# A change to a kernel

A Trainium2 kernel in Tile. Each change is traced through the code before it is run; then its result is given, and at the end why.

## The inputs

From the reference program:

~~~python
kernel_name = 'mk_gnn_resnorm_d1_gnn_768_125b85'
~~~

The reference program's inputs, by name, type and shape:

~~~text
x: float32 [10000, 768]
src: int32 [170000]
dst: int32 [170000]
L0_gnn_W1: float32 [768, 1024]
L0_gnn_a_src1: float32 [4, 256]
L0_gnn_a_dst1: float32 [4, 256]
L0_gnn_b1: float32 [1024]
L0_gnn_g1: float32 [1024]
L0_gnn_be1: float32 [1024]
L0_gnn_Wr1: float32 [768, 1024]
L0_gnn_br1: float32 [1024]
L0_gnn_W2: float32 [1024, 768]
L0_gnn_a_src2: float32 [1, 768]
L0_gnn_a_dst2: float32 [1, 768]
L0_gnn_b2: float32 [768]
L0_gnn_g2: float32 [768]
L0_gnn_be2: float32 [768]
L0_gnn_Wr2: float32 [1024, 768]
L0_gnn_br2: float32 [768]
~~~

## The kernel

This version passes the check below. Parts that the changes do not touch are left out, as marked.

~~~python
import itertools
import math
from contextlib import ExitStack, contextmanager
import concourse.bass as bass
import concourse.tile as tile
from concourse import mybir
from concourse._compat import with_exitstack
from concourse.bass import ds
from concourse.masks import make_identity
F32 = mybir.dt.float32
I32 = mybir.dt.int32
AF = mybir.ActivationFunctionType
OP = mybir.AluOpType
AX = mybir.AxisListType
P = 128
BANK = 512
BIG = 1.0e30
SLOPE = 0.2
EPS = 1e-5
NO_NODE = 1 << 20
DEGREES = 64
LISTS = 4
G = 4
RING1 = 28
RING2 = 40
LEAD = 3
ON_PE1 = 2
ON_PE = 3
def chunk_counts(n_edges):
    used = n_edges // P + 1
    return used, -(-used // P) * P + G
def slot_counts(n_nodes, n_edges):
    rate = max(n_edges / n_nodes - 1.0, 0.1)
    tails, term, below = [], math.exp(-rate), 0.0
    for k in range(DEGREES):
        below += term
        tails.append(max(n_nodes * (1.0 - below), 0.0))
        term *= rate / (k + 1)
    counts = []
    for t in range(-(-n_nodes // P)):
        room = t * P if t else 0.002
        k = next((k for k, m in enumerate(tails)
                  if m + 4.0 * math.sqrt(m * (1.0 - m / n_nodes)) * (t > 0) <= room), DEGREES - 3)
        counts.append(min(k + 1, DEGREES - 2))
    return counts
@with_exitstack
def gnn_kernel(ctx, tc, x, x_cols, src, dst, src_col, dst_col, W1, a_src1, a_dst1, b1, g1, be1, Wr1, br1,
# ... lines 48 to 52 left out
    C1, C2 = H1 * DH1, H2 * DH2
    R1, R2 = C1 + 2 * H1, C2 + 2 * H2
    NT = -(-N // P)
    NP = NT * P
    NCH = src_col.shape[1]
    NA = dst.shape[0] // (P * P)
    CAPS = slot_counts(N, n_edges)
    SLOTS = [c + 1 for c in CAPS]
    FIRST = [sum(SLOTS[:t]) for t in range(NT)]
    PSUM = bass.MemoryType.PSUM
    K0, K1 = D0 // P, C1 // P
    dram = ctx.enter_context(tc.tile_pool(name="dram", bufs=1, space=bass.MemoryType.DRAM))
    table1 = dram.tile([NP + 1, R1], F32, name="table1")
    table2 = dram.tile([NP + 1, R2], F32, name="table2")
    res2 = dram.tile([NP, C2], F32, name="res2")
    h1_d = dram.tile([NT, P, C1], F32, name="h1_d")
    shift = dram.tile([1, C2], F32, name="shift")
    order_d = [dram.tile([NP, 4], I32, name=f"order{i}_d") for i in range(LISTS)]
    consts = ctx.enter_context(tc.tile_pool(name="consts", bufs=1))
    ps_big = ctx.enter_context(tc.tile_pool(name="ps_big", bufs=2, space=PSUM))
    ps_tr = None
    @contextmanager
    def psum_for_transposes():
        nonlocal ps_tr
        with tc.tile_pool(name="ps_tr", bufs=2, space=PSUM) as ps_tr:
            yield
    ident = consts.tile([P, P], F32, name="ident")
    make_identity(nc, ident)
    node = consts.tile([P, P], F32, name="node")
    nc.gpsimd.iota(node, pattern=[[1, P]], base=0, channel_multiplier=0,
                   allow_small_or_imprecise_dtypes=True)
    eps = consts.tile([P, 1], F32, name="eps")
    nc.vector.memset(eps, EPS)
    slots = consts.tile([P, FIRST[-1] + SLOTS[-1]], I32, name="slots")
    order = consts.tile([P, NT], I32, name="order")
    fits = consts.tile([1, 1], I32, name="fits")
    lift = consts.tile([P, 1], F32, name="lift")
    def spread(pool, v, name):
        n = v.shape[-1] if len(v.shape) == 1 else v.shape[0] * v.shape[1]
        b = pool.tile([P, n], F32, name=name)
        nc.scalar.dma_start(b, bass.AP(tensor=v.tensor, offset=v.offset, ap=[[0, P], [1, n]]))
        return b
    def weights(pool, w, name, more=0):
        k, n = w.shape
        s = pool.tile([P, k // P, n + more], F32, name=name)
        nc.sync.dma_start(s[:, :, :n], w.rearrange("(k p) n -> p k n", p=P))
        return s
    def transposed(pool, a, n, name):
        k = n // P
        aT = pool.tile([P, k, P], F32, name=name)
        for j in range(0, k, BANK // P):
            m = min(BANK // P, k - j)
            p = ps_tr.tile([P, BANK // P, P], F32, name="tr")
            for i in range(m):
                nc.tensor.transpose(p[:, i, :], a[:, (j + i) * P:(j + i + 1) * P], ident)
            nc.scalar.copy(aT[:, j:j + m, :], p[:, :m, :])
        return aT
    def product(aT, w, n):
        k = w.shape[1]
        p = ps_big.tile([P, 2 * BANK], F32, name="big")
        for c in range(0, n, BANK):
            e = min(n, c + BANK)
            for j in range(k):
                nc.tensor.matmul(p[:, c:e], aT[:, j, :], w[:, j, c:e], start=(j == 0), stop=(j == k - 1))
        return p
    def inverse_deviation(pool, a, n):
        k = -(-n // BANK)
        st = pool.tile([P, k, 6], F32, name="st")
        for j in range(k):
            nc.vector.bn_stats(st[:, j, :], a[:, j * (n // k):(j + 1) * (n // k)])
        mv = pool.tile([P, 2], F32, name="mv")
        nc.vector.bn_aggr(mv, st.rearrange("p k s -> p (k s)"))
        sd = pool.tile([P, 1], F32, name="sd")
        nc.scalar.activation(sd, mv[:, 1:2], AF.Sqrt, bias=eps)
        nc.vector.reciprocal(sd, sd)
        return mv[:, 0:1], sd
    def leaky(to, a):
        nc.vector.scalar_tensor_tensor(to, a, SLOPE, a, op0=OP.mult, op1=OP.max)
    def prepare():
        with tc.tile_pool(name="prep", bufs=1, side="right") as pool, \
                tc.tile_pool(name="prep2", bufs=2, side="right") as pool2:
            rows = pool.tile([P, NA, P], I32, name="rows")
            nc.sync.dma_start(rows, bass.AP(tensor=dst.tensor, offset=0, ap=[[P, P], [P * P, NA], [1, P]]))
            nxt = pool.tile([P, NA, P], I32, name="nxt")
            nc.sync.dma_start(nxt, bass.AP(tensor=dst.tensor, offset=1, ap=[[P, P], [P * P, NA], [1, P]]))
            info = pool.tile([P, NT, 4], I32, name="info")
            nc.vector.memset(info, 0)
            for d in order_d:
                nc.sync.dma_start(d.rearrange("(p j) f -> p (j f)", p=P), info.rearrange("p j f -> p (j f)"))
            fall = pool2.tile([P, NA * P], F32, name="less", bufs=1).rearrange("p (a e) -> p a e", e=P)
            nc.vector.tensor_tensor(fall, rows, nxt, op=OP.subtract)
            wrong = pool.tile([P, 3], F32, name="wrong")
            nc.vector.reduce_max(wrong[:, 0:1], fall.rearrange("p a e -> p (a e)"), axis=AX.X)
            last = pool.tile([P, NA], F32, name="last")
            nc.vector.tensor_copy(last, rows[:, :, P - 1])
            most = pool.tile([P, NA, P], F32, name="most")
            for a in range(NA):
                p = ps_tr.tile([P, BANK // P, P], F32, name="tr")
                nc.tensor.transpose(p[:, 0, :], last[:, a:a + 1].to_broadcast([P, P]), ident)
                nc.vector.tensor_copy(most[:, a, :], p[:, 0, :])
            NB = NT + 1
            ids = pool.tile([P, NB], F32, name="ids")
            nc.gpsimd.iota(ids, pattern=[[1, NB]], base=0, channel_multiplier=NT,
                           allow_small_or_imprecise_dtypes=True)
            whole = pool.tile([P, NB], F32, name="whole")
            rest = pool.tile([P, NB], F32, name="rest")
            at = pool.tile([P, NB], I32, name="at")
            W, STEP = 8, 3
            yield
            def remainder(j, m, chunk):
                below = pool2.tile([P, STEP, P], F32, name="below", bufs=1)
                nc.vector.tensor_tensor(below[:, :m], chunk[:, :m],
                                        ids[:, j:j + m, None].to_broadcast([P, m, P]), op=OP.is_lt)
                nc.vector.reduce_sum(rest[:, j:j + m], below[:, :m], axis=AX.X)
            asked = []
            for j in range(0, NB, STEP):
                m = min(STEP, NB - j)
                for i in range(j, j + m):
                    less = pool2.tile([P, NA * P], F32, name="less", bufs=1)
# ... lines 172 to 174 left out
                chunk = pool2.tile([P, STEP, P], I32, name="chunk")
                for i in range(m):
                    nc.gpsimd.indirect_dma_start(
                        out=chunk[:, i, :], out_offset=None, in_=dst.rearrange("(c e) o -> c (e o)", e=P),
                        in_offset=bass.IndirectOffsetOnAxis(ap=at[:, j + i:j + i + 1], axis=0))
                for r in asked:
                    remainder(*r)
# ... lines 182 to 185 left out
            first = pool.tile([P, NB], F32, name="first")
            nc.vector.scalar_tensor_tensor(first, whole, float(P), rest, op0=OP.mult, op1=OP.add)
            count = pool.tile([P, NT], F32, name="count")
            nc.vector.tensor_sub(count, first[:, 1:], first[:, :NT])
            nc.vector.reduce_max(wrong[:, 1:2], count, axis=AX.X)
            nc.vector.tensor_scalar_add(wrong[:, 1:2], wrong[:, 1:2], float(2 - DEGREES))
            D = DEGREES
            real = pool.tile([P, NT], F32, name="real")
            nc.vector.tensor_scalar(real, ids[:, :NT], float(N), None, op0=OP.is_lt)
            key = pool.tile([P, NT], F32, name="key")
            nc.vector.scalar_tensor_tensor(key, count, 1.0, real, op0=OP.add, op1=OP.mult)
            nc.vector.tensor_scalar(key, key, 0.0, float(D - 1), op0=OP.max, op1=OP.min)
            hot = pool.tile([P, NT, D], F32, name="hot")
            nc.vector.tensor_tensor(hot, key[:, :, None].to_broadcast([P, NT, D]),
                                    node[:, None, :D].to_broadcast([P, NT, D]), op=OP.is_equal)
            before = pool.tile([P, NT + 1, D], F32, name="before")
# ... lines 202 to 206 left out
            ones = pool.tile([P, P], F32, name="ones")
            nc.vector.memset(ones, 1.0)
            number = pool.tile([P, 1], F32, name="number")
            nc.gpsimd.iota(number, pattern=[[0, 1]], base=0, channel_multiplier=1,
                           allow_small_or_imprecise_dtypes=True)
            lower = pool.tile([P, P], F32, name="lower")
            nc.vector.tensor_scalar(lower, node, number, None, op0=OP.is_gt)
            yield
            p = ps_tr.tile([P, BANK // P, P], F32, name="tr")
            nc.tensor.matmul(p[:, 0, :D], ones, before[:, NT, :], start=True, stop=True)
            each = pool.tile([P, D], F32, name="each")
# ... lines 218 to 220 left out
            while s < D:
                more = pool.tile([P, D], F32, name=f"more{s}")
# ... lines 223 to 226 left out
            rank = pool.tile([P, NT], F32, name="rank")
            for j in range(0, NT, W):
                m = min(W, NT - j)
                p = ps_tr.tile([P, BANK // P, P], F32, name="tr").rearrange("p a b -> p (a b)")
                nc.tensor.matmul(p[:, :m * D], lower, hot[:, j:j + m, :], start=True, stop=False)
                nc.tensor.matmul(p[:, :m * D], ones, before[:, j:j + m, :], start=False, stop=True)
                place = pool2.tile([P, W, D], F32, name="place", bufs=1)
                nc.vector.tensor_tensor(place[:, :m], p[:, :m * D].rearrange("p (m d) -> p m d", d=D),
                                        base[:, None, :].to_broadcast([P, m, D]), op=OP.add)
                nc.vector.tensor_mul(place[:, :m], place[:, :m], hot[:, j:j + m, :])
                nc.vector.reduce_sum(rank[:, j:j + m], place[:, :m], axis=AX.X)
                if j // W % 2:
                    yield
            to = pool.tile([P, NT], I32, name="to")
            nc.vector.tensor_copy(to, rank)
            facts = pool.tile([P, NT, 4], I32, name="facts")
# ... lines 243 to 245 left out
            for j in range(NT):
                nc.gpsimd.indirect_dma_start(
                    out=order_d[j % LISTS][:, :], out_offset=bass.IndirectOffsetOnAxis(ap=to[:, j:j + 1], axis=0),
                    in_=facts[:, j, :], in_offset=None)
                if j % 10 == 9:
# ... lines 251 to 253 left out
            sorted_ = pool.tile([P, NT, 4], I32, name="sorted_")
            others = [pool.tile([P, NT, 4], I32, name=n) for n in ("rows", "nxt", "info")]
# ... lines 256 to 260 left out
            for other in others:
                nc.vector.tensor_add(sorted_, sorted_, other)
            nc.vector.tensor_copy(order, sorted_[:, :, 0])
            begin = pool.tile([P, NT], I32, name="begin")
            nc.vector.tensor_copy(begin, sorted_[:, :, 1])
            filled = pool.tile([P, NT], F32, name="filled")
            nc.vector.tensor_copy(filled, sorted_[:, :, 2])
            room = pool.tile([P, NT], F32, name="room")
# ... lines 269 to 273 left out
            nc.vector.tensor_sub(room, filled, room)
            nc.vector.reduce_max(wrong[:, 2:3], room, axis=AX.X)
            worst = pool.tile([P, 1], F32, name="worst")
            nc.vector.reduce_max(worst, wrong, axis=AX.X)
            yield
            p = ps_tr.tile([P, BANK // P, P], F32, name="tr")
            nc.tensor.transpose(p[:, 0, :], worst.to_broadcast([P, P]), ident)
            nc.vector.reduce_max(wrong[:, 0:1], p[:, 0, :], axis=AX.X)
            nc.vector.tensor_scalar(fits, wrong[0:1, 0:1], 0.0, None, op0=OP.is_le)
            def listed(t, window):
                k = CAPS[t]
                have = pool2.tile([P, CAPS[0]], F32, name="have")
                nc.vector.tensor_scalar(have[:, :k], node[:, :k], filled[:, t:t + 1], None, op0=OP.is_lt)
                got = pool2.tile([P, CAPS[0]], F32, name="got")
                nc.vector.tensor_scalar(got[:, :k], window[:, :k], float(-NP), None, op0=OP.add)
                nc.vector.tensor_mul(got[:, :k], got[:, :k], have[:, :k])
                nc.vector.tensor_scalar_add(slots[:, FIRST[t] + 1:FIRST[t] + 1 + k], got[:, :k], float(NP))
                nc.vector.tensor_copy(slots[:, FIRST[t]:FIRST[t] + 1], order[:, t:t + 1])
            asked = []
            for t in range(NT):
                k = CAPS[t]
                window = pool2.tile([P, CAPS[0]], I32, name="window", bufs=10)
                nc.gpsimd.indirect_dma_start(
                    out=window[:, :k], out_offset=None, in_=src,
                    in_offset=bass.IndirectOffsetOnAxis(ap=begin[:, t:t + 1], axis=0))
                asked.append((t, window))
                if t % 4 == 3:
# ... lines 301 to 305 left out
            for r in asked:
                listed(*r)
    def gather(to, table, index, **more):
        nc.gpsimd.indirect_dma_start(out=to, out_offset=None, in_=table,
                                     in_offset=bass.IndirectOffsetOnAxis(ap=index, axis=0), **more)
    def divided(small, h_, acc, total, bias, heads, dh):
        inv = small.tile([P, heads], F32, name="inv")
        nc.vector.tensor_scalar(inv, total, 1e-16, None, op0=OP.add)
        nc.vector.reciprocal(inv, inv)
        for h in range(heads):
            s = slice(h * dh, (h + 1) * dh)
            if bias is None:
                nc.vector.tensor_scalar(h_[:, s], acc[:, s], inv[:, h:h + 1], None, op0=OP.mult)
            else:
                nc.vector.scalar_tensor_tensor(h_[:, s], acc[:, s], inv[:, h:h + 1], bias[:, s],
                                               op0=OP.mult, op1=OP.add)
    class Ring:
        def __init__(self, pool, table, row, size):
            self.table, self.size, self.issued = table, size, 0
            self.rows = pool.tile([P, size, row], F32, name="ring")
        def fetch(self, upto):
            for q in range(self.issued, min(upto, FIRST[-1] + SLOTS[-1])):
                gather(self.slot(q), self.table[:, :], slots[:, q:q + 1])
                self.issued = q + 1
        def slot(self, q):
            return self.rows[:, q % self.size, :]
        def parts(self, lo, hi):
            while lo < hi:
                r = lo % self.size
                m = min(hi - lo, self.size - r)
                yield lo, lo + m, self.rows[:, r:r + m, :]
                lo += m
    def logits(small, ring, lo, hi, ad, heads, c, top=None):
        n = hi - lo
        e = small.tile([P, ring.size, heads], F32, name="e")[:, :n]
        for a, b, rows in ring.parts(lo, hi):
            nc.vector.tensor_tensor(e[:, a - lo:b - lo], rows[:, :, c:c + heads],
                                    ad[:, None, :].to_broadcast([P, b - a, heads]), op=OP.add)
        leaky(e, e)
        new = small.tile([P, heads], F32, name="new")
        nc.vector.reduce_max(new, e.rearrange("p k h -> p h k"), axis=AX.X)
        if top is not None:
            nc.vector.tensor_max(new, new, top)
        nc.vector.tensor_tensor(e, e, new[:, None, :].to_broadcast([P, n, heads]), op=OP.subtract)
        nc.scalar.activation(e, e, AF.Exp)
        return e, new
    def normalised(small, e, heads):
        total = small.tile([P, heads], F32, name="total")
        nc.vector.reduce_sum(total, e.rearrange("p k h -> p h k"), axis=AX.X)
        nc.vector.tensor_scalar(total, total, 1e-16, None, op0=OP.add)
        nc.vector.reciprocal(total, total)
        nc.vector.tensor_mul(e, e, total[:, None, :].to_broadcast([P, e.shape[1], heads]))
    def weigh(acc, row, e, dh, first=None, shared=False):
        if shared:
            for h in range(e.shape[1]):
                s = slice(h * dh, (h + 1) * dh)
                nc.scalar.activation(row[:, s], row[:, s], AF.Copy, scale=e[:, h:h + 1])
            c = e.shape[1] * dh
            nc.vector.tensor_add(acc[:, :c], acc[:, :c], row[:, :c])
            return
        for h in range(e.shape[1]):
            s = slice(h * dh, (h + 1) * dh)
            nc.vector.scalar_tensor_tensor(acc[:, s], row[:, s], e[:, h:h + 1],
                                           (acc if first is None else first)[:, s], op0=OP.mult, op1=OP.add)
    def attend_parts(small, ring, acc, h_, ad, bias, heads, dh, t):
        c = heads * dh
        groups = -(-SLOTS[t] * 2 // ring.size)
        cuts = [FIRST[t] + SLOTS[t] * g // groups for g in range(groups + 1)]
        top = total = None
        nc.vector.memset(acc[:, :c], 0.0)
        for lo, hi in zip(cuts, cuts[1:]):
            e, new = logits(small, ring, lo, hi, ad, heads, c, top)
            part = small.tile([P, heads], F32, name="part")
            nc.vector.reduce_sum(part, e.rearrange("p k h -> p h k"), axis=AX.X)
            if top is not None:
                fade = small.tile([P, heads], F32, name="fade")
# ... lines 382 to 389 left out
            for q in range(lo, hi):
                weigh(acc, ring.slot(q), e[:, q - lo], dh, shared=heads > 1 and (q - lo) % 3)
                ring.fetch(q + 1 + ring.size)
        divided(small, h_, acc, total, bias, heads, dh)
    def deviation(small, a, n):
        k = -(-n // BANK)
        st = small.tile([P, k, 6], F32, name="st")
        for j in range(k):
            nc.vector.bn_stats(st[:, j, :], a[:, j * (n // k):(j + 1) * (n // k)])
        mv = small.tile([P, 2], F32, name="mv")
        nc.vector.bn_aggr(mv, st.rearrange("p k s -> p (k s)"))
        sd = small.tile([P, 1], F32, name="sd")
        nc.scalar.activation(sd, mv[:, 1:2], AF.Sqrt, bias=eps)
        return mv[:, 0:1], sd
    def scaled(to, a, n, mean_and_deviation, g, b):
        mean, inv = mean_and_deviation
        nc.vector.scalar_tensor_tensor(to, a[:, :n], mean, g, op0=OP.subtract, op1=OP.mult)
        nc.vector.reciprocal(inv, inv)
        nc.vector.scalar_tensor_tensor(to, to, inv, b, op0=OP.mult, op1=OP.add)
    def columns(to, a):
        p = ps_big.tile([P, 2 * BANK], F32, name="big").rearrange("p (k n) -> p k n", n=P)
        for i in range(to.shape[1]):
            nc.tensor.transpose(p[:, i, :], a[:, i * P:(i + 1) * P], ident)
        def move(j, e):
            return lambda: nc.scalar.copy(to[:, j:e, :], p[:, j:e, :])
        return [move(j, min(j + BANK // P, to.shape[1])) for j in range(0, to.shape[1], BANK // P)]
    def load(s, w):
        nc.sync.dma_start(s[:, :, :w.shape[1]], w.rearrange("(k p) n -> p k n", p=P))
    def spread_br1(pool, name):
        b = pool.tile([P, K1], F32, name="br1_c")
        with nc.allow_non_contiguous_dma(reason="1024 numbers"):
            nc.scalar.dma_start(b, br1.rearrange("(k p) -> p k", p=P))
        to = pool.tile([P, K1, P], F32, name=name)
        nc.vector.tensor_copy(to, b[:, :, None].to_broadcast([P, K1, P]))
        return to
    wp = ctx.enter_context(tc.tile_pool(name="wp", bufs=1, side="right"))
    w2, wr1 = (wp.tile([P, k, n], F32, name=s) for s, k, n in (("w2", K1, R2), ("wr1", K0, C1)))
    with tc.tile_pool(name="w1", bufs=1) as w1p, tc.tile_pool(name="l1", bufs=2) as io, \
            psum_for_transposes(), tc.manual_schedule():
        w1 = w1p.tile([P, K0, C1], F32, name="w1")
        xTs = {}
        def load_x(t):
            if t < NT:
                xTs[t] = io.tile([P, K0, P], F32, name="xT", bufs=3)
                nc.sync.dma_start(xTs[t], x_cols[t])
# ... lines 435 to 439 left out
        none = w1p.tile([P, R1], F32, name="none")[:1]
        nc.vector.memset(none[:, :C1], 0.0)
        nc.vector.memset(none[:, C1:], -BIG)
        nc.scalar.dma_start(table1[NP:NP + 1, :], none)
        nc.scalar.dma_start(table2[NP:NP + 1, :], none[:, C1 - C2:C1 + 2 * H2])
        b1_b = w1p.tile([P, R1], F32, name="none")[:, :C1]
        nc.scalar.dma_start(b1_b, bass.AP(tensor=b1.tensor, offset=b1.offset, ap=[[0, P], [1, C1]]))
        def weight_steps():
            brT = spread_br1(w1p, "brT")
            yield
            yield
            load(w2, W2)
            for i, a in enumerate((a_src2, a_dst2)):
                vec = spread(w1p, a, "a2")
                for k in range(K1):
                    yield
                    m = io.tile([P, C1], F32, name="scr")[:, :C2]
# ... lines 457 to 459 left out
            yield
            q = product(brT, w2, R2)
            row = io.tile([P, R1], F32, name="row")
            nc.scalar.copy(row[:, :R2], q[:, :R2])
# ... lines 464 to 466 left out
        for t in range(NT):
            p = product(xTs.pop(t), w1, C1)
            row = io.tile([P, R1], F32, name="row")
            nc.scalar.copy(row[:, :C1], p[:, :C1])
            for i, vec in enumerate((as_b, ad_b)):
                m = io.tile([P, C1], F32, name="scr")
# ... lines 473 to 477 left out
            nc.gpsimd.tensor_add(row[:, :C1], row[:, :C1], b1_b)
            load_x(t + 2)
            nc.sync.dma_start(table1[t * P:(t + 1) * P, :], row)
            next(steps, None)
        for _ in steps:
            pass
    def ordered_layer1():
        with tc.tile_pool(name="b1", bufs=1) as pool, tc.tile_pool(name="small1", bufs=2) as small, \
                tc.tile_pool(name="ps_acc1", bufs=2, space=PSUM) as ps_acc, tc.manual_schedule():
            ring = Ring(pool, table1, R1, RING1)
            ring.fetch(RING1)
            def fetch_x(t):
                xt = pool.tile([P, D0], F32, name="xt", bufs=2)
                gather(xt, x[:, :], order[:, t:t + 1])
                return xt
            xs = {t: fetch_x(t) for t in range(min(2, NT))}
            g1_b, be1_b = (spread(pool, v, n) for v, n in ((g1, "g1"), (be1, "be1")))
            def transposed_x(t):
                to = pool.tile([P, K0, P], F32, name="xT", bufs=2)
                return to, columns(to, xs[t])
            def weights_of(t):
                n = SLOTS[t]
                e, _ = logits(small, ring, FIRST[t], FIRST[t] + n, ring.slot(FIRST[t])[:, C1 + H1:], H1, C1)
                yield e
                normalised(small, e, H1)
                acc = ps_acc.tile([P, 2 * BANK], F32, name="acc")
                diagonals = pool.tile([P, ON_PE1 * H1, P], F32, name="diagonals")
# ... lines 505 to 507 left out
                for k in range(ON_PE1):
                    for i in range(H1):
                        c, d = i * DH1, (i + 1) * DH1
                        nc.tensor.matmul(acc[:, c:d], diagonals[:, k * H1 + i, :],
                                         ring.slot(FIRST[t] + k)[:, c:d],
                                         start=(k == 0 and c % BANK == 0),
                                         stop=(k == ON_PE1 - 1 and (d % BANK == 0 or d == C1)),
                                         skip_group_check=True)
                yield acc
            xT, moves = transposed_x(0)
            last = None
            ready = []
            for t in range(NT + 1):
                live, events = t < NT, []
                n = SLOTS[t] if live else 0
                whole = live and n <= ring.size
                if whole and not ready:
                    ready = list(weights_of(t))
                if last:
                    h, r, mean_rows = last
                    scaled(h, mean_rows, C1, deviation(small, mean_rows, C1), g1_b, be1_b)
                    nc.vector.scalar_tensor_tensor(h, h, 0.0, r[:, :C1], op0=OP.max, op1=OP.add)
                    hT = pool.tile([P, K1, P], F32, name="hT")
# ... lines 531 to 534 left out
                def dense():
                    nonlocal last, row, q
                    if last:
                        nc.sync.dma_start(h1_d[t - 1], hT.rearrange("p k n -> p (k n)"))
                        q = product(hT, w2, R2)
                        row = pool.tile([P, R2], F32, name="row")
                    last = [None, product(xT, wr1, C1), None] if live else None
                def next_x():
                    nonlocal xT, moves
                    if row is not None:
                        nc.scalar.copy(row, q[:, :R2])
                    if t + 1 < NT:
                        xT, moves = transposed_x(t + 1)
                events += [(ON_PE1 + 3, dense), (n * 3 // 4, next_x)]
                def due(k):
                    while events and events[0][0] <= k:
                        events.pop(0)[1]()
                if live:
                    h_ = pool.tile([P, C1], F32, name="h")
                    if whole:
                        e, acc = ready
                    else:
                        due(ON_PE1 + 3)
                        acc = ps_acc.tile([P, 2 * BANK], F32, name="acc")
                        ad = small.tile([P, H1], F32, name="ad")
                        nc.vector.tensor_copy(ad, ring.slot(FIRST[t])[:, C1 + H1:])
                        attend_parts(small, ring, acc, h_, ad, None, H1, DH1, t)
                    ready = []
                    ahead = iter(())
                    if whole and t + 1 < NT and SLOTS[t + 1] + LEAD <= ring.size:
                        ahead = weights_of(t + 1)
                    for k in range(n if whole else 0):
                        if k >= n - LEAD:
                            ready += itertools.islice(ahead, 1)
                        if k >= ON_PE1:
                            weigh(acc, ring.slot(FIRST[t] + k), e[:, k], DH1, shared=(k - ON_PE1) % 3)
                        ring.fetch(FIRST[t] + k + 1 + ring.size)
                        due(k)
                due(DEGREES)
                if row is not None:
                    nc.gpsimd.indirect_dma_start(
                        out=table2[:, :], out_offset=bass.IndirectOffsetOnAxis(ap=order[:, t - 1:t], axis=0),
                        in_=row, in_offset=None)
                if live:
                    last[0], last[2] = h_, acc if whole else h_
                    if t + 2 < NT:
                        xs[t + 2] = fetch_x(t + 2)
    def ordered_layer2():
        with tc.tile_pool(name="b2", bufs=1) as pool, tc.tile_pool(name="small2", bufs=2) as small, \
                tc.tile_pool(name="ps_acc2", bufs=2, space=PSUM) as ps_acc, tc.manual_schedule():
            ring = Ring(pool, table2, R2, RING2)
            ring.fetch(RING2)
            wr2, parts = w2[:, :, :C2], [wr1[:, k, :] for k in range(K0)]
            load(wr2, Wr2)
            b2_b, g2_b, be2_b = (spread(pool, v, n) for v, n in ((b2, "b2"), (g2, "g2"), (be2, "be2")))
            more = pool.tile([P, C2], F32, name="out")
            nc.scalar.dma_start(more, bass.AP(tensor=br2.tensor, offset=br2.offset, ap=[[0, P], [1, C2]]))
            nc.vector.tensor_add(be2_b, be2_b, more)
            more = pool.tile([P, C2], F32, name="out")
            nc.scalar.dma_start(more, shift.to_broadcast([P, C2]))
            nc.vector.tensor_add(b2_b, b2_b, more)
            q = product(spread_br1(pool, "brT"), wr2, C2)
            nc.vector.tensor_add(be2_b, be2_b, q[:, :C2])
            def fetch_x(t):
                hT, xt = parts[t % 2], parts[2 + t % 2][:, :D0]
                nc.sync.dma_start(hT, h1_d[t])
                gather(xt, x[:, :], order[:, t:t + 1])
                return hT.rearrange("p (k n) -> p k n", n=P), xt
            ones = pool.tile([1, P], F32, name="ones")
            nc.vector.memset(ones, 1.0)
            def weights_of(t):
                n = SLOTS[t]
                ad = small.tile([P, H2], F32, name="ad")
                nc.vector.tensor_add(ad, ring.slot(FIRST[t])[:, C2 + H2:], lift)
                e, _ = logits(small, ring, FIRST[t], FIRST[t] + n, ad, H2, C2)
                yield e
                normalised(small, e, H2)
                acc = ps_acc.tile([P, 2 * BANK], F32, name="acc")
                diagonals = pool.tile([P, ON_PE, P], F32, name="diagonals")
                for k in range(ON_PE):
                    nc.scalar.activation(diagonals[:, k, :], ident, AF.Copy, scale=e[:, k, :])
                for c in range(0, C2, BANK):
                    d = min(C2, c + BANK)
                    nc.tensor.matmul(acc[:, c:d], ones, b2_b[0:1, c:d], start=True, stop=False)
                for k in range(ON_PE):
                    for c in range(0, C2, BANK):
                        d = min(C2, c + BANK)
                        nc.tensor.matmul(acc[:, c:d], diagonals[:, k, :], ring.slot(FIRST[t] + k)[:, c:d],
                                         start=False, stop=(k == ON_PE - 1))
                yield acc
            def residual(t):
                hT, xt = fetch_x(t)
                r = ps_big.tile([P, 2 * BANK], F32, name="big")
                for c in range(0, C2, BANK):
                    d = min(C2, c + BANK)
                    nc.tensor.matmul(r[:, c:d], ident, xt[:, c:d], start=True, stop=False)
                    for j in range(K1):
                        nc.tensor.matmul(r[:, c:d], hT[:, j, :], wr2[:, j, c:d], start=False,
                                         stop=(j == K1 - 1))
                return r
            rs = {0: residual(0)}
            last = None
            ready = []
            for t in range(NT + 1):
                live = t < NT
                n = SLOTS[t] if live else 0
                whole = live and n <= ring.size
                if whole and not ready:
                    ready = list(weights_of(t))
                if last:
                    h, r, mean_rows = last
                    scaled(h, mean_rows, C2, deviation(small, mean_rows, C2), g2_b, be2_b)
                    nc.vector.tensor_add(h, h, r[:, :C2])
                    mean, inv = deviation(small, h, C2)
                    o = pool.tile([P, C2], F32, name="out")
                def finish():
                    nc.vector.reciprocal(inv, inv)
                    less = small.tile([P, 1], F32, name="less")
                    nc.vector.scalar_tensor_tensor(less, mean, -1.0, inv, op0=OP.mult, op1=OP.mult)
                    nc.scalar.activation(o, h, AF.Identity, bias=less, scale=inv)
                if live:
                    r = rs.pop(t)
                    h_ = parts[4 + t % 2][:, :C2]
                    if whole:
                        e, acc = ready
                    else:
                        assert not last
                        acc = ps_acc.tile([P, 2 * BANK], F32, name="acc")
                        ad = small.tile([P, H2], F32, name="ad")
                        nc.vector.tensor_add(ad, ring.slot(FIRST[t])[:, C2 + H2:], lift)
                        attend_parts(small, ring, acc, h_, ad, b2_b, H2, DH2, t)
                    ready = []
                    ahead = iter(())
                    if whole and t + 1 < NT and SLOTS[t + 1] + LEAD <= ring.size:
                        ahead = weights_of(t + 1)
                    for k in range(n if whole else 0):
                        if k >= n - LEAD:
                            ready += itertools.islice(ahead, 1)
                        if k >= ON_PE:
                            weigh(acc, ring.slot(FIRST[t] + k), e[:, k], DH2)
                        ring.fetch(FIRST[t] + k + 1 + ring.size)
                        if last and k == ON_PE + 1:
                            finish()
                        if t + 1 < NT and not k:
                            rs[t + 1] = residual(t + 1)
                    if t + 1 < NT and t + 1 not in rs:
                        rs[t + 1] = residual(t + 1)
                elif last:
                    finish()
                if last:
                    nc.gpsimd.indirect_dma_start(
                        out=out, out_offset=bass.IndirectOffsetOnAxis(ap=order[:, t - 1:t], axis=0),
                        in_=o, in_offset=None, bounds_check=N - 1, oob_is_err=False)
                last = (h_, r, acc if whole else h_) if live else None
    def general_path():
        def scaled_norm(small, a, n, g, b):
            mean, inv = inverse_deviation(small, a, n)
            nc.vector.scalar_tensor_tensor(a, a, mean, g, op0=OP.subtract, op1=OP.mult)
            nc.vector.scalar_tensor_tensor(a, a, inv, b, op0=OP.mult, op1=OP.add)
        def plain_norm(small, a, n):
            mean, inv = inverse_deviation(small, a, n)
            nc.vector.tensor_scalar(a, a, mean, inv, op0=OP.subtract, op1=OP.mult)
        def after_layer1(work, small, acc, total, xt, wr1, w2, wr2, vec):
            b1_b, g1_b, be1_b, br1_b = vec
            h = work.tile([P, C1], F32, name="h")
            r = product(transposed(work, xt, D0, "xT"), wr1, C1)
            rb = work.tile([P, C1], F32, name="rb")
            nc.vector.tensor_add(rb, r[:, :C1], br1_b)
# ... lines 703 to 705 left out
            hT = transposed(work, h, C1, "hT")
            q = product(hT, w2, R2)
            row = work.tile([P, R2], F32, name="row")
            nc.scalar.copy(row, q[:, :R2])
            q = product(hT, wr2, C2)
            nc.vector.tensor_add(xt, q[:, :C2], xt)
            return row, xt
        def after_layer2(keep, small, acc, total, r2, vec):
            b2_b, g2_b, be2_b = vec
            h = keep.tile([P, C2], F32, name="h")
            divided(small, h, acc, total, b2_b, H2, DH2)
            scaled_norm(small, h, C2, g2_b, be2_b)
            nc.vector.tensor_add(h, h, r2)
            plain_norm(small, h, C2)
            return h
        def layer2_vectors(pool):
            b2_b, g2_b, be2_b, br2_b = (spread(pool, v, n) for v, n in
                                        ((b2, "b2"), (g2, "g2"), (be2, "be2"), (br2, "br2")))
            nc.vector.tensor_add(be2_b, be2_b, br2_b)
            return b2_b, g2_b, be2_b
        def rows_of(t):
            return min(P, N - t * P)
        def find_bounds(bounds):
            with tc.tile_pool(name="find", bufs=1) as pool:
                rows = pool.tile([P, NA, P], I32, name="rows")
                nc.sync.dma_start(rows, bass.AP(tensor=dst.tensor, offset=0,
                                                ap=[[P, P], [P * P, NA], [1, P]]))
                ends = pool.tile([P, 2, NA], F32, name="ends")
                nc.vector.tensor_reduce(ends[:, 0], rows, axis=AX.X, op=OP.min)
                nc.vector.tensor_reduce(ends[:, 1], rows, axis=AX.X, op=OP.max)
                least, most = (pool.tile([P, NA, P], F32, name=n) for n in ("least", "most"))
                for i, to in enumerate((least, most)):
                    for a in range(NA):
                        p = ps_tr.tile([P, BANK // P, P], F32, name="tr")
                        nc.tensor.transpose(p[:, 0, :], ends[:, i, a:a + 1].to_broadcast([P, P]), ident)
                        nc.vector.tensor_copy(to[:, a, :], p[:, 0, :])
                span = pool.tile([P, 2], F32, name="span")
# ... lines 743 to 745 left out
                hit = pool.tile([P, NA * P], F32, name="hit")
# ... lines 747 to 750 left out
                at = pool.tile([P, NA * P], F32, name="at")
                got = pool.tile([P, 2], F32, name="got")
                for i, (step, base) in enumerate(((-1, NA * P), (1, 1))):
                    nc.gpsimd.iota(at, pattern=[[step, NA * P]], base=base, channel_multiplier=0,
                                   allow_small_or_imprecise_dtypes=True)
                    nc.vector.tensor_mul(at, at, hit)
                    nc.vector.reduce_max(got[:, i:i + 1], at, axis=AX.X)
                nc.vector.tensor_scalar(got[:, 0:1], got[:, 0:1], -1.0, float(NA * P), op0=OP.mult, op1=OP.add)
                nc.vector.tensor_tensor(got[:, 0:1], got[:, 0:1], got[:, 1:2], op=OP.min)
                nc.vector.tensor_copy(bounds, got)
        def attend_chunks(keep, work, small, lists, table, row, heads, dh, t):
# ... lines 762 to 764 left out
            acc = keep.tile([P, row], F32, name="gacc")
            nc.sync.dma_start(acc, table[t * P:(t + 1) * P, :])
            top = keep.tile([P, heads], F32, name="top")
            nc.vector.tensor_copy(top, acc[:, c:c + heads])
            total = keep.tile([P, heads], F32, name="total")
            nc.vector.memset(total, 1.0)
            adm = keep.tile([P, 2 * heads], F32, name="adm")
            nc.vector.tensor_copy(adm[:, :heads], acc[:, c + heads:])
            tmp = small.tile([P, heads], F32, name="tmp")
# ... lines 774 to 779 left out
            with tc.For_i(lo, hi, G) as i:
                idx = small.tile([P, G], I32, name="idx")
                nc.vector.tensor_copy(idx, srcs[:, ds(i, G)])
                own = small.tile([P, G], F32, name="own")
                nc.vector.tensor_scalar(own, dsts[:, ds(i, G)], float(-t * P), None, op0=OP.add)
                xg = work.tile([P, G, row], F32, name="gx")
                for g in range(G):
                    gather(xg[:, g, :], table[:, :], idx[:, g:g + 1])
                hot = work.tile([P, G, P], F32, name="ghot")
                nc.vector.tensor_tensor(hot, node[:, None, :].to_broadcast([P, G, P]),
                                        own[:, :, None].to_broadcast([P, G, P]), op=OP.is_equal)
                off = work.tile([P, G, P], F32, name="off")
                nc.gpsimd.tensor_scalar(off, hot, BIG, -BIG, op0=OP.mult, op1=OP.add)
                hotT = work.tile([P, G, P], F32, name="hotT")
                ph = ps_tr.tile([P, BANK // P, P], F32, name="tr")
# ... lines 795 to 797 left out
                tops = small.tile([P, G, heads], F32, name="tops")
                for g in range(0, G, zg):
                    z = work.tile([P, zg, heads, P], F32, name="z")
# ... lines 801 to 803 left out
                    pz = ps_tr.tile([P, BANK // P, P], F32, name="tr")
# ... lines 805 to 808 left out
                best = small.tile([P, heads], F32, name="best")
                nc.vector.reduce_max(best, tops.rearrange("p g h -> p h g"), axis=AX.X)
                nc.vector.tensor_max(top, top, best)
                tmp = small.tile([P, heads], F32, name="tmp")
                nc.vector.tensor_add(tmp, top, adm[:, :heads])
                new = small.tile([P, heads], F32, name="gnew")
                leaky(new, tmp)
                fade = small.tile([P, heads], F32, name="gfade")
# ... lines 817 to 819 left out
                sel = ps_tr.tile([P, BANK // P, P], F32, name="tr").rearrange("p a b -> p (a b)")
# ... lines 821 to 823 left out
                e = small.tile([P, G, heads], F32, name="ge")
# ... lines 825 to 829 left out
                tot = ps_tr.tile([P, BANK // P, P], F32, name="tr")[:, 0, :heads]
                agg = ps_big.tile([P, 2 * BANK], F32, name="big")
                for g in range(G):
                    nc.tensor.matmul(tot, hot[:, g, :], e[:, g, :], start=(g == 0), stop=(g == G - 1))
                for g in range(G):
                    wt = work.tile([P, heads, P], F32, name="wt")
# ... lines 836 to 851 left out
        with ExitStack() as s:
            s.enter_context(psum_for_transposes())
            lp = s.enter_context(tc.tile_pool(name="lists", bufs=1))
            srcs = lp.tile([P, NCH], I32, name="srcs")
            nc.sync.dma_start(srcs, src_col)
            dsts = lp.tile([P, NCH], I32, name="dsts")
            nc.scalar.dma_start(dsts, dst_col)
            bounds = lp.tile([P, 2], I32, name="bounds")
# ... lines 860 to 863 left out
            with tc.tile_pool(name="gkeep", bufs=1) as keep, tc.tile_pool(name="gwork", bufs=1) as work, \
                    tc.tile_pool(name="gsmall", bufs=1) as small:
                for t in range(NT):
                    xt = keep.tile([P, D0], F32, name="xt")
# ... lines 868 to 875 left out
            with tc.tile_pool(name="gv2", bufs=1) as vp, tc.tile_pool(name="gkeep2", bufs=1) as keep, \
                    tc.tile_pool(name="gwork2", bufs=1) as work, tc.tile_pool(name="gsmall2", bufs=1) as small:
                vec2 = layer2_vectors(vp)
                for t in range(NT):
                    r2 = keep.tile([P, C2], F32, name="r2")
# ... lines 881 to 892 left out
_FLOATS = ["W1", "a_src1", "a_dst1", "b1", "g1", "be1", "Wr1", "br1",
           "W2", "a_src2", "a_dst2", "b2", "g2", "be2", "Wr2", "br2"]
def kernel(**inputs):
# ... lines 896 to 902 left out
    def filled(a, n, value):
        b = np.full(n * P, value, a.dtype)
        b[:a.shape[0]] = a
        return b.reshape(n, P)
# ... lines 907 to 923 left out
    args = [nc.dram_tensor(k, a.shape, mybir.dt.from_np(a.dtype), kind="ExternalInput").ap()
            for k, a in arrays.items()]
    out = nc.dram_tensor("out_0_dram", shape, F32, kind="ExternalOutput").ap()
# ... lines 927 to 931 left out
~~~

## The check

Each version is built for the chip and then run in the instruction-level simulator with its race detector on. The run must end, and the outputs must be finite and agree with the reference within bounds. A version can fail by a data race, a semaphore race, a deadlock, NaN or inf, wrong values, a read of memory that it has not written, or a refusal by the build. The simulator fills memory that was never written with NaN and refuses most reads of bytes that still belong to an earlier tile. Tile gives a tile its slot at its first write; tiles of one tag take their slots in the order in which the code first writes them, while other ready work may be reordered; a deadlock over slots is found when the kernel is built.

## Change 1, to the kernel above

~~~diff
--- before.py
+++ after.py
@@ -58,7 +58,8 @@
     NA = dst.shape[0] // (P * P)
     CAPS = slot_counts(N, n_edges)
     SLOTS = [c + 1 for c in CAPS]
-    FIRST = [sum(SLOTS[:t]) for t in range(NT)]
+    FIRST = [sum(SLOTS[t + 1:]) for t in range(NT)]
+    TOTAL = FIRST[0] + SLOTS[0]
     PSUM = bass.MemoryType.PSUM
     K0, K1 = D0 // P, C1 // P
     dram = ctx.enter_context(tc.tile_pool(name="dram", bufs=1, space=bass.MemoryType.DRAM))
@@ -83,7 +84,7 @@
                    allow_small_or_imprecise_dtypes=True)
     eps = consts.tile([P, 1], F32, name="eps")
     nc.vector.memset(eps, EPS)
-    slots = consts.tile([P, FIRST[-1] + SLOTS[-1]], I32, name="slots")
+    slots = consts.tile([P, TOTAL], I32, name="slots")
     order = consts.tile([P, NT], I32, name="order")
     fits = consts.tile([1, 1], I32, name="fits")
     lift = consts.tile([P, 1], F32, name="lift")
@@ -324,7 +325,7 @@
             self.table, self.size, self.issued = table, size, 0
             self.rows = pool.tile([P, size, row], F32, name="ring")
         def fetch(self, upto):
-            for q in range(self.issued, min(upto, FIRST[-1] + SLOTS[-1])):
+            for q in range(self.issued, min(upto, TOTAL)):
                 gather(self.slot(q), self.table[:, :], slots[:, q:q + 1])
                 self.issued = q + 1
         def slot(self, q):
@@ -481,16 +482,20 @@
             next(steps, None)
         for _ in steps:
             pass
+    SLOTS, FIRST = SLOTS[::-1], FIRST[::-1]
+    def nodes(t):
+        return order[:, NT - 1 - t:NT - t]
     def ordered_layer1():
         with tc.tile_pool(name="b1", bufs=1) as pool, tc.tile_pool(name="small1", bufs=2) as small, \
                 tc.tile_pool(name="ps_acc1", bufs=2, space=PSUM) as ps_acc, tc.manual_schedule():
             ring = Ring(pool, table1, R1, RING1)
-            ring.fetch(RING1)
+            ring.fetch(SLOTS[0])
             def fetch_x(t):
                 xt = pool.tile([P, D0], F32, name="xt", bufs=2)
-                gather(xt, x[:, :], order[:, t:t + 1])
+                gather(xt, x[:, :], nodes(t))
                 return xt
             xs = {t: fetch_x(t) for t in range(min(2, NT))}
+            ring.fetch(RING1)
             g1_b, be1_b = (spread(pool, v, n) for v, n in ((g1, "g1"), (be1, "be1")))
             def transposed_x(t):
                 to = pool.tile([P, K0, P], F32, name="xT", bufs=2)
@@ -573,7 +578,7 @@
                 due(DEGREES)
                 if row is not None:
                     nc.gpsimd.indirect_dma_start(
-                        out=table2[:, :], out_offset=bass.IndirectOffsetOnAxis(ap=order[:, t - 1:t], axis=0),
+                        out=table2[:, :], out_offset=bass.IndirectOffsetOnAxis(ap=nodes(t - 1), axis=0),
                         in_=row, in_offset=None)
                 if live:
                     last[0], last[2] = h_, acc if whole else h_
@@ -583,22 +588,21 @@
         with tc.tile_pool(name="b2", bufs=1) as pool, tc.tile_pool(name="small2", bufs=2) as small, \
                 tc.tile_pool(name="ps_acc2", bufs=2, space=PSUM) as ps_acc, tc.manual_schedule():
             ring = Ring(pool, table2, R2, RING2)
-            ring.fetch(RING2)
+            ring.fetch(SLOTS[0])
             wr2, parts = w2[:, :, :C2], [wr1[:, k, :] for k in range(K0)]
             load(wr2, Wr2)
             b2_b, g2_b, be2_b = (spread(pool, v, n) for v, n in ((b2, "b2"), (g2, "g2"), (be2, "be2")))
             more = pool.tile([P, C2], F32, name="out")
             nc.scalar.dma_start(more, bass.AP(tensor=br2.tensor, offset=br2.offset, ap=[[0, P], [1, C2]]))
             nc.vector.tensor_add(be2_b, be2_b, more)
+            brT = spread_br1(pool, "brT")
             more = pool.tile([P, C2], F32, name="out")
             nc.scalar.dma_start(more, shift.to_broadcast([P, C2]))
             nc.vector.tensor_add(b2_b, b2_b, more)
-            q = product(spread_br1(pool, "brT"), wr2, C2)
-            nc.vector.tensor_add(be2_b, be2_b, q[:, :C2])
             def fetch_x(t):
                 hT, xt = parts[t % 2], parts[2 + t % 2][:, :D0]
                 nc.sync.dma_start(hT, h1_d[t])
-                gather(xt, x[:, :], order[:, t:t + 1])
+                gather(xt, x[:, :], nodes(t))
                 return hT.rearrange("p (k n) -> p k n", n=P), xt
             ones = pool.tile([1, P], F32, name="ones")
             nc.vector.memset(ones, 1.0)
@@ -633,8 +637,11 @@
                                          stop=(j == K1 - 1))
                 return r
             rs = {0: residual(0)}
+            q = product(brT, wr2, C2)
+            ring.fetch(RING2)
             last = None
             ready = []
+            assert SLOTS[0] <= ring.size
             for t in range(NT + 1):
                 live = t < NT
                 n = SLOTS[t] if live else 0
@@ -658,7 +665,8 @@
                     if whole:
                         e, acc = ready
                     else:
-                        assert not last
+                        if last:
+                            finish()
                         acc = ps_acc.tile([P, 2 * BANK], F32, name="acc")
                         ad = small.tile([P, H2], F32, name="ad")
                         nc.vector.tensor_add(ad, ring.slot(FIRST[t])[:, C2 + H2:], lift)
@@ -675,6 +683,8 @@
                         ring.fetch(FIRST[t] + k + 1 + ring.size)
                         if last and k == ON_PE + 1:
                             finish()
+                        if not t and k == n - LEAD:
+                            nc.vector.tensor_add(be2_b, be2_b, q[:, :C2])
                         if t + 1 < NT and not k:
                             rs[t + 1] = residual(t + 1)
                     if t + 1 < NT and t + 1 not in rs:
@@ -683,7 +693,7 @@
                     finish()
                 if last:
                     nc.gpsimd.indirect_dma_start(
-                        out=out, out_offset=bass.IndirectOffsetOnAxis(ap=order[:, t - 1:t], axis=0),
+                        out=out, out_offset=bass.IndirectOffsetOnAxis(ap=nodes(t - 1), axis=0),
                         in_=o, in_offset=None, bounds_check=N - 1, oob_is_err=False)
                 last = (h_, r, acc if whole else h_) if live else None
     def general_path():
~~~

### Trace

1. Hunks in order.
   - `FIRST` becomes suffix sums, and `TOTAL` is new.
   - `slots` is sized by `TOTAL`, and `Ring.fetch` is bounded by `TOTAL`.
   - After the steps drain, `SLOTS, FIRST` are reversed and `nodes(t)` selects column `NT-1-t` of `order`.
   - Layer 1: `ring.fetch(SLOTS[0])`, the x gathers, then `ring.fetch(RING1)`; the scatter uses `nodes(t - 1)`.
   - Layer 2: the same split fetch. `brT` is built earlier. `q = product(brT, ...)` moves after `residual(0)` (PSUM tag `big`, two slots).
   - Layer 2: its add into `be2_b` moves into tile 0's loop at `k == n - LEAD`.
   - Layer 2: an assert on `SLOTS[0]` is added, `assert not last` becomes `finish()`, and the output scatter uses `nodes(t - 1)`.

2. Index arithmetic. Take SLOTS = [36, 20, 12], NT = 3. The new FIRST is [32, 12, 0] and TOTAL = 32 + 36 = 68. `listed` writes tile 0 at columns 32..67, tile 1 at 12..31, tile 2 at 0..11. After reversal SLOTS = [12, 20, 36] and FIRST = [0, 12, 32], so new t = 0 reads columns 0..11, which old tile 2 wrote. `nodes(0)` = `order[:, 2:3]`, old tile 2; `nodes(2)` = `order[:, 0:1]`. For a scatter at t = 3, `nodes(2)` is the tile finished last. `h1_d[t-1]` is written, and `h1_d[t]` read, in the same new numbering. These agree.

3. Question: can `listed` see the reversed lists? It reads `FIRST[t]` late, as a closure, and `CAPS` stays unreversed. The reversal follows `for _ in steps: pass`. The lines that build `steps` are left out. `prepare` uses `ps_tr`, which exists only inside that `with` (and later in the general path), so its body likely ends there. `attend_parts` uses only SLOTS and FIRST, both reversed. The general path's printed lines use neither.

4. Layer 1 ring, first trips. `fetch(12)` issues q = 0..11, two x gathers follow, then `fetch(28)` issues 12..27. At t = 0, k = 0, `fetch(29)` issues q = 28 into slot 0, after its weighing and the PE reads in program order. At k = n - LEAD = 9 the ring has been issued up to 9 + 28 = 37 = FIRST[1] + 25. `SLOTS[t + 1] + LEAD <= ring.size` allows at most 25 slots, so `logits` for t = 1 reads only issued rows. Increasing sizes do not break this formula.

5. Layer 1, last tile larger than the ring (36 > 28). `ahead` stays empty at the tile before, since 39 > 28. At t = NT-1 the ring holds FIRST+28 rows. `attend_parts` has groups = ceil(72/28) = 3 and cuts of 12 slots. During the first group the fetches reach FIRST+12+28, capped at TOTAL. `ad` is copied out before slot FIRST is overwritten.

6. That branch now runs with `last` set. `due(ON_PE1 + 3)` runs `dense`: it takes q, then a new residual product. PSUM `big` order is r(t-1) and x(t) live; r is freed by the relu add, hT takes its slot, and q and the new r take the slots of hT and x(t) once these are copied out. `next_x` copies `row` at `due(DEGREES)`, and no `big` tile is wanted in between. Tag `h` has one slot: the new `h_` is first written in `divided`, after the old h has been scaled and transposed (those transpose lines are left out). At t = NT, `scaled(h, mean_rows, ...)` works in place, elementwise. The scatter of `row` then goes to `nodes(NT-1)`.

7. Layer 2 large tile. If it exceeds 40 slots, `if last: finish()` runs once there; the other calls are in the `whole` loop and under `elif last`, so there is no double reciprocal. `h_` comes from `parts[4 + t % 2]`, while xt and hT use parts 0..3.

8. Layer 2 small first tile. At t = 0 there is no `last`, so `k == ON_PE + 1` is not needed. The add needs n >= LEAD = 3. The smallest tile already has to supply `ON_PE` = 3 slots for `e[:, k, :]`, so n - 3 >= 0 and the add runs once. The first use of `be2_b` in `scaled` is at t = 1, behind it on VectorE, and Tile supplies the semaphore.

9. `brT` and `br1_c` keep their pool and tags. Tag `out`: the first `more` is read by an add before the second is written. `ones` and `wr2` are unaffected. A VectorE add with one PSUM input is legal. There is no growth in SBUF.

10. PSUM `big` in layer 2, the serious place. r(0) takes one slot and q the other. At t = 0, k = 0, `rs[t + 1] = residual(t + 1)` writes a third tile. r(0) is read last at t = 1 (`tensor_add(h, h, r[:, :C2])`) and q at k = n - 3. So with n = 12 the third tile's first write is traced nine trips before either release. Is there a cycle? TensorE stops at residual(1).

11. What VectorE needs before q's add: the weighings of tile 0 (acc(0) was filled by TensorE before residual(1)), the ring rows (issued already) and `ad` and `logits` of tile 1, which use VectorE and ScalarE only. acc(1) on TensorE comes at k = n - 2, after q's add in order. GpSimd's gathers wait on weighings and on TensorE reads already queued ahead; the xt gather for t = 1 goes into `parts[3]`, whose earlier readers belong to layer 1. Hence q's add runs, q's slot frees, and residual(1) proceeds.

12. If the slot handed over were r(0)'s instead: its reader at t = 1 needs `deviation` of acc(0) and tile 1's `normalised` ahead of it on VectorE. ScalarE ahead of that makes tile 1's diagonals, which of TensorE need only its reads for tile 0. No acc(1) value is needed before that add. Still no cycle, only a stall. What remains is whether `manual_schedule` lets VectorE run ahead of a blocked TensorE at build; a globally serial order would find no free slot. Slot waits as stated leave other ready work free to go.

13. Later trips: r(2) at t = 1, k = 0 finds r(0) already released. The last trip, t = NT, allocates no `big` tile.

14. Weighing. Indices, ring and node order agree; no access is unordered or unwritten in the printed lines. The riskiest new access is residual(1)'s write into a full `big` tag; it is closed by `nc.vector.tensor_add(be2_b, be2_b, q[:, :C2])`, which depends on nothing behind that write. A pass is forecast, with a build deadlock over `big` as the main remaining risk.

Verdict before the run: it passes the check (chance of passing: 62 in 100).

### Result

The version passed the check. It also gave the right result on a Trainium2 chip.

## Why change 1 passed

A near version deadlocked:

~~~text
DeadlockException: Deadlock detected!
Tile big_23589 (needed by I-23590, InstMatmult from kernel.py::117) is waiting for a slot of tag 'big' (without tag= or offset=, a tile's tag is its name) of pool 'ps_big' (bufs=2); all of that tag's slots are held by big_23393, big_23539.
If the tiles on a line above must be live at the same time, raise bufs= for their tag or give some of them another tag.
  line 937, in kernel: with tile.TileContext(nc) as tc:
~~~

From that version to this one:

~~~diff
--- before.py
+++ after.py
@@ -638,4 +638,5 @@
                 return r
             rs = {0: residual(0)}
+            q = product(brT, wr2, C2)
             ring.fetch(RING2)
             last = None
@@ -684,5 +685,4 @@
                             finish()
                         if not t and k == n - LEAD:
-                            q = product(brT, wr2, C2)
                             nc.vector.tensor_add(be2_b, be2_b, q[:, :C2])
                         if t + 1 < NT and not k:
~~~

The weak point is tag `big` of `ps_big`, which has two slots, around tile 0 of layer 2. `rs = {0: residual(0)}` takes one slot, and `residual(1)` takes another at `not k`. `r(0)` is read last at t = 1, in `nc.vector.tensor_add(h, h, r[:, :C2])`.

Here `q = product(brT, wr2, C2)` stands right after `residual(0)`, so the first writes come in the order r(0), q, r(1). Only r(1) has to wait. q's slot is freed by `nc.vector.tensor_add(be2_b, be2_b, q[:, :C2])` at `k == n - LEAD`. Ahead of that add, behind `residual(1)` in the code, VectorE has only tile 0's weighings and tile 1's `ad` and `logits`; none of these needs r(1) or any matmul behind it.

The near version called `product` at `k == n - LEAD`, so the order was r(0), r(1), q. Its message says that a matmul tile `big_23589` waits while `big_23393` and `big_23539` hold all slots. These are likely q, r(0) and r(1). r(0)'s last read sits behind q's add in the traced VectorE code, and `scaled` at t = 1 also needs the updated `be2_b`, so q waits on itself.

The deciding rule, first write in code order with `bufs=2`, comes from the check's text and the message; the order of the calls comes from the code.

The trace in hindsight. The forecast was right. Steps 10 and 11 decided it: they found r(1) waiting in a full tag and showed that q's add depends on nothing behind it.

Step 4 has a slip: "q = 28 into slot 0, after its weighing and the PE reads". Row 0 is not weighed by `weigh`, because `if k >= ON_PE1` with `ON_PE1 = 2` skips k = 0; its attention reads are the matmuls and `logits`. The conclusion there stands.

The other numbers recount correctly: TOTAL 68, 25 rows ready at k = 9, 3 groups, add at k = 9 for n = 12.

Step 3 rested on left-out lines for where `prepare` ends. The result settles the doubt in step 12: `manual_schedule` did not make a blocked TensorE hold back VectorE at build.

To carry over. When a PSUM tile's producer or consumer moves across other tiles of a two-slot tag, list the tag's first writes in code order. For each one that must wait, check that the last read of a holder does not itself depend on the waiting tile, nor on anything held behind its first write.
